# A change to a kernel

A Trainium2 kernel in raw Bass. Each change is traced through the code before it is run; then its result is given, and at the end why.

## The inputs

From the reference program:

~~~python
kernel_name = 'mk_adaln_d1_jaxref_r8_e1b811'
~~~

The reference program's inputs, by name, type and shape:

~~~text
L0_attn_embeddings: float32 [16, 256, 128]
L0_attn_guidance_trajectories: float32 [64, 128]
L0_ffn_wqkv: float32 [2, 128, 1536]
L0_ffn_q_scale: float32 [2, 64]
L0_ffn_k_scale: float32 [2, 64]
L0_ffn_wo: float32 [2, 512, 128]
L0_ffn_ln_g: float32 [2, 128]
L0_ffn_ln_b: float32 [2, 128]
L0_ffn_w1: float32 [2, 128, 682]
L0_ffn_b1: float32 [2, 682]
L0_ffn_w2: float32 [2, 341, 128]
L0_ffn_b2: float32 [2, 128]
L0_c: float32 [16, 128]
L0_wmod: float32 [128, 768]
~~~

## The kernel

This version passes the check below. Parts that the changes do not touch are left out, as marked.

~~~python
from contextlib import ExitStack
import concourse.bass as bass
from concourse import mybir
F32 = mybir.dt.float32
F32R = mybir.dt.float32r
BF16 = mybir.dt.bfloat16
I32 = mybir.dt.int32
ALU = mybir.AluOpType
ACT = mybir.ActivationFunctionType
AX_X = mybir.AxisListType.X
P = 128
SEQ = 256
TILES = 4
# ... lines 14 to 17 left out
HID_CHUNKS = [(0, 128), (128, 128), (256, HID - 256)]
GUIDES = 64
# ... lines 20 to 28 left out
N_ROWS = ROW_B1 + 6 * DEPTH
MOD_SA, MOD_CA, MOD_GA, MOD_SB, MOD_CB, MOD_GB = range(6)
FF, NEW, PROJ, STORE = "ff", "new", "proj", "store"
# ... lines 32 to 81 left out
def unit_of(i, slot, kind):
    if kind == NEW:
        return i if slot == 2 else i + 1
    if kind == PROJ:
        return i - 1 if slot < 2 else i
    if kind == "a":
        return i if slot == 3 else i - 1
    return i - 1
def runs(i, slot, step, turns):
    return not isinstance(i, int) or 0 <= unit_of(i, slot, step[0]) < turns
class BankTurns:
    def __init__(self, turns):
        self.turns = turns
# ... lines 95 to 97 left out
        for slot in range(4):
# ... lines 99 to 103 left out
    def before(self, i, key):
        count = 0
        for other in self.steps:
            if other == key:
                break
            if self.bank[other] == self.bank[key] and runs(i, other[0], other[1], self.turns):
                count += 1
        return count
    def whole(self, i, bank):
        return sum(self.bank[k] == bank and runs(i, k[0], k[1], self.turns) for k in self.steps)
    def of(self, i, slot, step, n=0):
# ... lines 115 to 117 left out
        if isinstance(i, int):
            return bank, sum(self.whole(j, bank) for j in range(-1, i)) + self.before(i, key)
        return bank, i * full + (self.whole(-1, bank) + self.whole(0, bank) - full + self.before(None, key))
def past(count):
    return not isinstance(count, int) or count > 0
def adaln_block(nc, x, traj, wqkv, q_scale, k_scale, wo, ln_g, ln_b, w1, b1, w2, b2, c, wmod,
                eye, masks, band, rotary, out):
    n_seq = x.shape[0]
    units = n_seq * SEQ // UNIT
    turns = units // 2
    bank_turns = BankTurns(turns)
    with ExitStack() as ctx:
        def sb(name, shape, dt=F32):
            return ctx.enter_context(nc.sbuf_tensor(name, shape, dt))
        def sem(name):
            return ctx.enter_context(nc.semaphore(name))
        dense = [ctx.enter_context(nc.psum_tensor(f"dense{k}", [P, 512], F32)) for k in range(DENSE_BANKS)]
        pair = [[ctx.enter_context(nc.psum_tensor(f"pair{k}{m}", [P, 512], F32)) for m in range(2)] for k in range(2)]
        mixed = ctx.enter_context(nc.psum_tensor("mixed", [P, 512], F32))
# ... lines 137 to 139 left out
        band_s = sb("band_s", [P, 2, SEQ])
        tables = sb("tables", [P, DEPTH, 2, 4, DH])
        three_halves = sb("three_halves", [P, 32])
        columns = sb("columns", [P, N_ROWS])
        guides = sb("guides", [GUIDES, P])
        dots_by = sb("dots_by", [P, GUIDES + P])
        mod = sb("mod", [P, 6, n_seq])
        gate_a = sb("gate_a", [P, n_seq, P])
        wq_hi, wq_lo = sb("wq_hi", [P, DEPTH, QKV], F32R), sb("wq_lo", [P, DEPTH, QKV], F32R)
        w1_hi, w1_lo = sb("w1_hi", [P, DEPTH, 2 * HID], F32R), sb("w1_lo", [P, DEPTH, 2 * HID], F32R)
        wo_s = sb("wo_s", [P, DEPTH, 4, P])
# ... lines 151 to 158 stand in the diff
        xn = sb("xn", [P, TILES, P])
        h_a = sb("h_a", [P, 2, SEQ])
        step_t = sb("step_t", [P, 2, SEQ])
# ... lines 162 to 168 stand in the diff
        squares = sb("squares", [P, 2, UNIT])
        space = sb("space", [P, 8 * UNIT])
        turned_c = space[:, 0:4 * UNIT].rearrange("p (t m n) -> p t m n", t=2, m=2)
        turned_s = space[:, 4 * UNIT:].rearrange("p (t m n) -> p t m n", t=2, m=2)
        gelu = space[:, 0:2 * UNIT].rearrange("p (c n) -> p c n", c=2)
        hidden = space[:, 2 * UNIT:5 * UNIT].rearrange("p (c n) -> p c n", c=3)
# ... lines 175 to 180 left out
        moments = sb("moments", [P, TILES, 6])
        mean_var = sb("mean_var", [P, TILES, 2])
        half, root, scratch = sb("half", [P, 32]), sb("root", [P, 32]), sb("scratch", [P, 32])
        half_f, root_f, scratch_f = sb("half_f", [P, 4]), sb("root_f", [P, 4]), sb("scratch_f", [P, 4])
        moments_f = sb("moments_f", [P, TILES, 6])
        mean_var_f = sb("mean_var_f", [P, TILES, 2])
# ... lines 187 to 205 left out
        sign = places[:, 1536:1536 + n_seq]
        const_in, w_in, wo_in, rows_in, table_in = sem("const_in"), sem("w_in"), sem("wo_in"), sem("rows_in"), sem("table_in")
        rows_cleared, setup_self = sem("rows_cleared"), sem("setup_self")
        setup_pe, setup_act, setup_dve, setup_pool = (
            sem("setup_pe"), sem("setup_act"), sem("setup_dve"), sem("setup_pool"))
        weights_ready = sem("weights_ready")
# ... lines 212 to 224 stand in the diff
        v_crossed = [[sem(f"v_crossed{s}{p}") for p in range(2)] for s in range(2)]
        turned, kept, scored, maxed = sem("turned"), sem("kept"), sem("scored"), sem("maxed")
        exped, flipped, flip_kept = sem("exped"), sem("flipped"), sem("flip_kept")
        mixed_full, mix_self, mix_normed = sem("mixed_full"), sem("mix_self"), sem("mix_normed")
        out_turned, out_kept, projected, attended = sem("out_turned"), sem("out_kept"), sem("projected"), sem("attended")
        def att(i, slot):
            return 1 - slot % 2, (0, 1, 1, 0)[slot], i * 4 + slot - 3
        def stream(slot):
            return slot % 2
        def ff(i, slot):
            return (0 if slot < 2 else 1), i * 4 + slot - 4, i * 4 + slot - 3
# ... lines 236 to 239 left out
        def proj(i, slot):
            return (1 if slot < 2 else 0), i * 4 + slot - 2
        def crossed_by(i, slot):
            return 32 * (i * 2 + (-1, 0, 0, 1)[slot])
        def bank(i, slot, step, n=0):
            return dense[bank_turns.of(i, slot, step, n)[0]]
        def filled_at(i, slot, step, n=0):
            b, before = bank_turns.of(i, slot, step, n)
            return filled[b], before + 1
        def read_at(i, slot, step, n=0):
            b, before = bank_turns.of(i, slot, step, n)
            return emptied[b], before + 1
        def read_before(i, slot, step, n=0):
            b, before = bank_turns.of(i, slot, step, n)
            return emptied[b], before
        def refilled(i, slot, step, n=0):
            return past(bank_turns.of(i, slot, step, n)[1])
        def empty(i, slot, step, n=0):
            return emptied[bank_turns.of(i, slot, step, n)[0]]
        def every_turn(eng, name, take, after_first=None):
            def turn(i):
                for slot in range(4):
                    for step in ORDER[name][slot]:
                        if runs(i, slot, step, turns):
# ... lines 264 to 268 left out
            with eng.Fori(1, turns - 1) as i:
                turn(i)
            turn(turns - 1)
            turn(turns)
        def rot(layer, t, which):
            row = tables[:, layer, t % 2, which, :].rearrange("p (o a b) -> p o a b", o=1, a=2)
            return row.broadcast_to([P, HEADS, 2, DH // 2])
# ... lines 276 to 284 stand in the diff
            def load_x(unit, s):
                at = unit * 4 + 2 * s
                seqs = x[bass.ds(at, 2)] if not isinstance(unit, int) else x[at:at + 2]
                sp.dma_start(x_in[s][:, :, :], seqs.rearrange("b (t p) d -> p (b t) d", p=P)).then_inc(x_loaded[s], 16)
            load_x(0, 0)
            sp.dma_start(eye_s[:, :], eye).then_inc(const_in, 16)
# ... lines 291 to 298 left out
            for row, rows in ((ROW_LN_G, ln_g), (ROW_LN_B, ln_b), (ROW_B2, b2)):
                sp.dma_start(vectors[row:row + DEPTH, :], rows).then_inc(rows_in, 16)
            for l in range(DEPTH):
                for m in range(2):
                    row = ROW_B1 + 6 * l + 3 * m
                    sp.dma_start(vectors[row:row + 2, :],
                                 b1[l, m * HID:m * HID + 2 * P].rearrange("(c p) -> c p", p=P)).then_inc(rows_in, 16)
                    sp.dma_start(vectors[row + 2:row + 3, 0:HID - 2 * P],
# ... lines 307 to 315 left out
            def store_result(i, slot):
                s = stream(slot)
                sp.wait_ge(*read_at(i, slot, (STORE, "turn")))
                at = (i - 1) * 4 + 2 * s
                seqs = out[bass.ds(at, 2)] if not isinstance(i, int) else out[at:at + 2]
                sp.dma_start(seqs.rearrange("b (t p) d -> p (b t) d", p=P), result).then_inc(stored, 16)
            def cross_values(i, slot, p):
                s = stream(slot)
                if runs(i, slot, (PROJ, "tile", 2 * p, 2), turns):
                    for t, half_ in ((2 * p, 1), (2 * p + 1, 0)):
                        sp.wait_ge(*read_at(i, slot, (PROJ, "tile", t, 2)))
                        rows = slice(WIN * half_, WIN * half_ + WIN)
                        sp.dma_start(v_cross[s][rows, p, :, :], v[s][rows, t, :, :]).then_inc(v_crossed[s][p], 16)
            def turn(i, last):
                for slot in range(4):
                    s = stream(slot)
                    cross_values(i, slot, 0)
                    if slot > 1:
                        if runs(i, slot, (STORE, "turn"), turns):
# ... lines 335 to 340 left out
            with sp.Fori(1, turns - 1) as i:
                turn(i, False)
            turn(turns - 1, True)
            turn(turns, True)
            sp.wait_ge(stored, 16 * (units + 1))
        @block.tensor
        def _(pe):
            def done(ins, i, slot, step, n=0):
                ins.then_inc(filled[bank_turns.of(i, slot, step, n)[0]], 1)
            def turn_four(to, rows):
                for k in range(4):
                    last = pe.transpose(to[:, k * P:(k + 1) * P], rows(k), eye_s[:, :])
                return last
# ... lines 354 to 366 left out
            for b in range(n_seq):
                to = pair[b // 8][b // 4 % 2]
# ... lines 369 to 372 left out
            def attention(i, slot, step):
                s, layer, before = att(i, slot)
# ... lines 375 to 384 left out
                if what == "turn":
# ... lines 386 to 390 left out
                    turn_four(banks[0], lambda k: qk[s][:, t, k * P:(k + 1) * P]).then_inc(turned, 1)
                    turn_four(banks[1], lambda k: qk[s][:, t, INNER + k * P:INNER + (k + 1) * P]).then_inc(turned, 1)
                elif what == "score":
# ... lines 394 to 397 left out
                    for hh in range(4):
                        for w in range(2):
                            for m in range(2):
                                rows = slice(DH * m, DH * (m + 1))
# ... lines 402 to 413 left out
                elif what == "flip":
                    for m in range(2):
                        pe.wait_ge(exped, 2 * tau + m + 1)
                        turn_four(banks[m], lambda k: probs[:, 2 * (t % 2) + m, k, :]).then_inc(flipped, 1)
                elif what == "mix":
                    for m in range(2):
# ... lines 420 to 422 left out
                        if t == 0 and m == 0:
                            if past(before):
                                pe.wait_ge(attended, before)
                        if m == 0:
                            if slot:
                                pe.wait_ge(*read_at(i, slot - 1, (PROJ, "tile", t, 2)))
                        if m == 0 and t % 2:
                            pe.wait_ge(v_crossed[s][t // 2], crossed_by(i, slot))
                        for hh in range(4):
                            head = 2 * hh + m
                            for w in range(2):
                                values = v_cross[s][:, t // 2, head, :] if (t % 2 and w == 0) else v[s][:, t, head, :]
                                last = pe.matmul((mixed, banks[1])[m][w * WIN:(w + 1) * WIN, hh * VW:(hh + 1) * VW],
# ... lines 436 to 438 left out
                elif what == "out":
                    pe.wait_ge(mix_normed, 2 * tau + 2)
                    turn_four(banks[0], lambda k: o_rows[:, t % 2, k * P:(k + 1) * P]).then_inc(out_turned, 1)
            def split_product(to, w_hi, w_lo, h_cols):
                pe.matmul(to, w_hi, h_hi[:, h_cols], start=True, stop=False)
# ... lines 444 to 458 stand in the diff
                        pe.wait_ge(*read_before(i, slot, step))
                    to = bank(i, slot, step)
                    done(turn_four(to, lambda k: hn[:, k * P:(k + 1) * P]), i, slot, step)
                elif what == "up":
                    at, n = HID_CHUNKS[step[2]]
                    if step[2] == 0:
                        pe.wait_ge(ff_lo, before + 1)
                    for m, base in enumerate((HID, 0)):
                        if refilled(i, slot, step, m):
                            pe.wait_ge(*read_before(i, slot, step, m))
                        to = bank(i, slot, step, m)
                        cols = slice(base + at, base + at + n)
                        done(split_product(to[0:n, :], w1_hi[:, layer, cols], w1_lo[:, layer, cols], slice(0, UNIT)),
                             i, slot, step, m)
                elif what == "down":
                    if refilled(i, slot, step):
                        pe.wait_ge(*read_before(i, slot, step))
                    to = bank(i, slot, step)
                    for k, (_, n) in enumerate(HID_CHUNKS):
                        pe.wait_ge(*read_at(i, slot, (FF, "up", k), 1))
                        last = pe.matmul(to[:, :], w2_s[0:n, layer, k, :], hidden[0:n, k, :], start=(k == 0), stop=(k == 2))
                    done(last, i, slot, step)
            def new_unit(i, slot, step):
                before = new(i, slot)
                what = step[1]
                if what == "turn":
# ... lines 485 to 487 left out
                    to = bank(i, slot, step)
                    done(turn_four(to, lambda k: xn[:, k, :]), i, slot, step)
                elif what == "dots":
                    pe.wait_ge(new_steps, before + 1)
                    for m in range(2):
                        if refilled(i, slot, step, m):
                            pe.wait_ge(*read_before(i, slot, step, m))
                        to = bank(i, slot, step, m)
                        for k in range(2):
                            j = 2 * m + k
                            last = pe.matmul(to[:, k * (GUIDES + P):(k + 1) * (GUIDES + P)],
# ... lines 499 to 501 left out
                elif what == "mix":
# ... lines 503 to 505 left out
                    to = bank(i, slot, step)
                    for b in range(2):
                        pe.matmul(to[0:GUIDES, b * SEQ:(b + 1) * SEQ], weighed[:, 2 * b, P + 1:P + 1 + GUIDES],
                                  band_s[:, 0, :], start=True, stop=False, skip_group_check=True)
                        last = pe.matmul(to[0:GUIDES, b * SEQ + P:(b + 1) * SEQ], weighed[:, 2 * b + 1, P + 1:P + 1 + GUIDES],
                                         band_s[:, 1, P:SEQ], start=False, stop=True, skip_group_check=True)
                    done(last, i, slot, step)
                elif what == "sum":
                    pe.wait_ge(*read_at(i, slot, (NEW, "mix")))
                    for m in range(2):
                        if refilled(i, slot, step, m):
                            pe.wait_ge(*read_before(i, slot, step, m))
                        to = bank(i, slot, step, m)
                        for k in range(2):
                            o = to[:, k * VS:k * VS + P + 1]
# ... lines 521 to 529 left out
                elif what == "stream":
# ... lines 531 to 533 left out
                    to = bank(i, slot, step)
                    done(turn_four(to, lambda k: xn[:, k, :]), i, slot, step)
            def projections(i, slot, step):
                layer, before = proj(i, slot)
# ... lines 538 to 540 left out
                if t == 0 and m == 0:
                    pe.wait_ge(qkv_lo, before + 1)
# ... lines 543 to 549 left out
                to = bank(i, slot, step)
# ... lines 551 to 554 left out
            def take(i, slot, step):
                if step[0] == "a":
                    attention(i, slot, step)
                elif step[0] == FF:
                    feed_forward(i, slot, step)
                elif step[0] == NEW:
                    new_unit(i, slot, step)
                elif step[0] == PROJ:
                    projections(i, slot, step)
                elif step == (STORE, "turn"):
# ... lines 565 to 567 left out
                    to = bank(i, slot, step)
                    done(turn_four(to, lambda k: hn[:, k * P:(k + 1) * P]), i, slot, step)
            def after_first():
                for t in range(TILES):
                    pe.wait_ge(*read_at(0, 3, (PROJ, "tile", t, 2)))
            every_turn(pe, "pe", take, after_first)
        @block.scalar
        def _(act):
            act.wait_ge(const_in, 64)
            act.activation(crow, crow, ACT.Silu).then_inc(setup_act, 1)
            def attention(i, slot, step):
                s, layer, before = att(i, slot)
                if step[1] in ("project", "mix", "unit"):
# ... lines 581 to 584 left out
                if what == "turn":
# ... lines 586 to 589 left out
                    act.activation(q_t[:, t % 2, :, :], banks[0][:, :].rearrange("p (k n) -> p k n", k=4),
                                   ACT.Copy).then_inc(kept, 1)
                    act.wait_ge(turned, 2 * tau + 2)
                    cols = slice(0, P) if t % 2 else slice(P, 2 * P)
                    act.activation(k_t[:, :, cols], banks[1][:, :].rearrange("p (k n) -> p k n", k=4),
                                   ACT.Copy).then_inc(kept, 1)
                elif what == "score":
                    for m in range(2):
# ... lines 598 to 601 left out
                        for hh in range(4):
                            last = act.activation(probs[:, ring, hh, :], banks[m][:, hh * P:(hh + 1) * P], ACT.Exp,
                                                  bias=neg_max[:, ring, hh:hh + 1], scale=1.0)
                        last.then_inc(exped, 1)
                elif what == "flip":
                    for m in range(2):
                        act.wait_ge(flipped, 2 * tau + m + 1)
                        if past(2 * tau + m - 3):
                            act.wait_ge(mixed_full, 2 * tau + m - 3)
                        act.activation(probs_t[:, 2 * (t % 2) + m, :, :],
                                       banks[m][:, :].rearrange("p (k n) -> p k n", k=4), ACT.Copy).then_inc(flip_kept, 1)
                elif what == "out":
                    act.wait_ge(out_turned, tau + 1)
                    if past(before):
# ... lines 616 to 633 stand in the diff
                                   bias=columns[:, ROW_LN_B + layer:ROW_LN_B + layer + 1]).then_inc(empty(i, slot, step), 1)
                    act.activation(spare_a[:, 0:1], three_halves[:, 0:1], ACT.Gelu)
                elif what == "up":
                    chunk = step[2]
                    n = HID_CHUNKS[chunk][1]
                    act.wait_ge(*filled_at(i, slot, step, 0))
                    src = bank(i, slot, step, 0)
                    if chunk == 0 and slot > 1 and runs(i, slot, (PROJ, "split"), turns):
                        act.wait_ge(added, 8 * (proj(i, slot)[1] + 1))
                    if chunk == 2:
                        act.wait_ge(*read_at(i, slot, (FF, "up", 0), 1))
                    row = ROW_B1 + 6 * layer + 3 + chunk
                    act.activation(gelu[0:n, chunk % 2, :], src[0:n, :], ACT.Gelu, bias=columns[0:n, row:row + 1],
                                   scale=1.0).then_inc(empty(i, slot, step, 0), 1)
                    if chunk == 2:
                        act.activation(spare_a[:, 1:2], three_halves[:, 0:1], ACT.Exp)
            def new_unit(i, slot, step):
                before = new(i, slot)
                what = step[1]
                if what in ("turn", "stream"):
                    act.wait_ge(*filled_at(i, slot, step))
                    src = bank(i, slot, step)
                    add, scale = (MOD_SA, MOD_CA) if what == "turn" else (MOD_SB, MOD_CB)
                    to = h_a if what == "turn" else y_new[1 - stream(slot)]
# ... lines 658 to 666 stand in the diff
                        act.wait_ge(*filled_at(i, slot, step, m))
                        src = bank(i, slot, step, m)
                        for k in range(2):
                            j = 2 * m + k
                            at = k * (GUIDES + P) + GUIDES
                            last = act.activation(weighed[:, j, 0:P], src[:, at:at + P], ACT.Square,
                                                  accum_out=col[:, SS, j:j + 1])
                    last.then_inc(new_squares, 1)
                elif what == "sims":
                    act.wait_ge(new_sims, before + 1)
                    act.activation(col[:, TANH, :], col[:, MAG, :], ACT.Tanh, scale=2.0)
                    for j in range(TILES):
                        at = (j % 2) * (GUIDES + P)
                        last = act.activation(expd[:, j, :], bank(i, slot, (NEW, "dots"), j // 2)[:, at:at + GUIDES], ACT.Exp,
                                              scale=col[:, F_SIM, j:j + 1], bias=col[:, BIAS, j:j + 1],
                                              accum_out=col[:, SUM_E, j:j + 1])
                    last.then_inc(new_exp, 1)
                elif what == "mix":
                    act.wait_ge(*filled_at(i, slot, step))
                    src = bank(i, slot, step)
                    act.activation(guide_mix, src[0:GUIDES, :], ACT.Copy).then_inc(empty(i, slot, step), 1)
# ... lines 688 to 702 stand in the diff
                    src = bank(i, slot, step)
                    if m < 2:
                        if past(2 * tau + m - 1):
                            act.wait_ge(summed, 2 * tau + m - 1)
                        last = act.activation(squares[:, m, :], src[:, :], ACT.Square)
                        if m in COS_ON_POOL:
                            if past(2 * tau + m - 3):
                                act.wait_ge(added, 2 * tau + m - 3)
                            last = act.activation(turned_c[:, t % 2, m, :], src[:, :], ACT.Copy)
                        last.then_inc(squared, 1)
                    else:
                        heads = src[:, :].rearrange("p (h d) -> p h d", h=HEADS)
                        act.activation(v[s][:, t, :, 0:DH], heads, ACT.Copy).then_inc(empty(i, slot, step), 1)
            def take(i, slot, step):
                if step[0] == "a":
                    attention(i, slot, step)
                elif step[0] == FF:
                    feed_forward(i, slot, step)
                elif step[0] == NEW:
                    new_unit(i, slot, step)
                elif step[0] == PROJ:
                    projections(i, slot, step)
# ... lines 725 to 732 stand in the diff
        def _(dve):
            class Chain:
                def __init__(self, sem_, base):
                    self.sem, self.count = sem_, base
                def done(self, ins, fixed=False):
                    ins.then_inc(self.sem, 1)
                    self.count = self.count + 1
                    dve.wait_ge(self.sem, self.count)
                    if fixed:
                        dve.tensor_copy(spare[:, :], three_halves[:, 0:1])
            def rsqrt_seed(root_, half_, ins_sem):
                dve.tensor_scalar(root_.bitcast(I32), half_.bitcast(I32), -0.5, RSQRT_SEED, ALU.mult, ALU.add).then_inc(ins_sem, 1)
# ... lines 745 to 750 left out
            own.done(dve.tensor_reduce(g_half, gnorm, AX_X, ALU.add))
            own.done(dve.tensor_scalar(g_half, g_half, 1e-16, 0.5, ALU.max, ALU.mult))
            own.done(dve.tensor_scalar(g_root.bitcast(I32), g_half.bitcast(I32), -0.5, RSQRT_SEED, ALU.mult, ALU.add))
            for _ in range(3):
                own.done(dve.tensor_tensor(g_tmp, g_root, g_root, ALU.mult))
                own.done(dve.tensor_tensor(g_tmp, g_tmp, g_half, ALU.mult))
                own.done(dve.tensor_scalar(g_tmp, g_tmp, -1.0, 1.5, ALU.mult, ALU.add))
# ... lines 758 to 765 left out
            dve.tensor_copy(columns[:, :], pair[1][0][:, 0:N_ROWS])
            dve.wait_ge(setup_pe, 4)
            own.done(dve.tensor_copy(mod[:, :, :], pair[1][1][:, 0:6 * n_seq].rearrange("p (m s) -> p m s", m=6)))
            for row in (MOD_CA, MOD_CB):
                dve.tensor_scalar(mod[:, row, :], mod[:, row, :], 1.0, None, ALU.add)
            for row in (MOD_GA, MOD_GB):
                gate = mod[:, row, :]
# ... lines 773 to 775 left out
                own.done(dve.scalar_tensor_tensor(gate, sign, -1.0, gate, ALU.add, ALU.mult))
            dve.tensor_copy(gate_wide, mod[:, MOD_GA, :].rearrange("p (s o) -> p s o", o=1)
                            .broadcast_to([P, n_seq, P])).then_inc(setup_dve, 1)
            def finish_setup(part):
                if part == 0:
# ... lines 781 to 788 left out
                    dve.tensor_tensor(wq_lo[:, :, :], stage_q, wq_hi[:, :, :].bitcast(F32),
                                      ALU.subtract).then_inc(weights_ready, 1)
                else:
                    dve.wait_ge(setup_dve, 4)
                    dve.tensor_tensor(w1_lo[:, :, :], stage_1, w1_hi[:, :, :].bitcast(F32),
                                      ALU.subtract).then_inc(weights_ready, 1)
# ... lines 795 to 800 left out
                                  .broadcast_to([P, 4 * HEADS, DH]), ALU.mult).then_inc(qk_ready, 1)
            def attention(i, slot, step):
                s, layer, before = att(i, slot)
                what = step[1]
                if what == "unit":
                    unit_length(s, before, 1)
# ... lines 807 to 814 stand in the diff
                if what == "score":
                    for m in range(2):
                        dve.wait_ge(scored, 2 * tau + m + 1)
                        dve.tensor_reduce(neg_max[:, 2 * (t % 2) + m, :],
                                          pair[t % 2][m][:, :].rearrange("p (k n) -> p k n", k=4), AX_X, ALU.max,
                                          negate=True).then_inc(maxed, 1)
                elif what == "mix":
                    for m in range(2):
                        heads = (mixed, pair[t % 2][1])[m][:, 0:4 * VW].rearrange("p (k n) -> p k n", k=4)
# ... lines 824 to 832 left out
            def layer_stats(src, moments_, mean_var_, half_, root_, chain, seeded):
                for j in range(TILES):
                    last = dve.bn_stats(moments_[:, j, :], src(j))
                chain.done(last, fixed=True)
                for j in range(TILES):
                    last = dve.bn_aggr(mean_var_[:, j, :], moments_[:, j, :])
                chain.done(last)
                chain.done(dve.tensor_scalar(half_, mean_var_[:, :, 1], 1e-5, 0.5, ALU.add, ALU.mult))
                rsqrt_seed(root_, half_, seeded)
            def normalise(to, src, mean_var_, root_):
                for j in range(TILES):
                    last = dve.tensor_scalar(to(j), src(j), mean_var_[:, j, 0:1], root_[:, j:j + 1], ALU.subtract, ALU.mult)
                return last
            def feed_forward(i, slot, step):
                layer, before, _ = ff(i, slot)
                what = step[1]
                if what == "stats":
                    dve.wait_ge(*filled_at(i, slot, step))
                    src = bank(i, slot, step)
                    layer_stats(lambda j: src[:, j * P:(j + 1) * P], moments_f, mean_var_f, half_f[:, :], root_f[:, :],
                                Chain(ff_self, 3 * before), ff_seeded)
                elif what == "norm":
                    dve.wait_ge(ff_rooted, before + 1)
                    dve.wait_ge(stored, 16 * (max(store(i, slot), store(i, 2)) + 1) if isinstance(i, int)
                                else 16 * (store(i, max(slot, 2)) + 1))
                    src = bank(i, slot, (FF, "stats"))
                    normalise(lambda j: hn[:, j * P:(j + 1) * P], lambda j: src[:, j * P:(j + 1) * P],
                              mean_var_f, root_f).then_inc(empty(i, slot, (FF, "stats")), 1)
                elif what == "hi":
                    if slot > 1 and runs(i, slot, (PROJ, "split"), turns):
                        dve.wait_ge(*filled_at(i, slot, (PROJ, "tile", TILES - 1, 2)))
                    dve.wait_ge(*read_at(i, slot, (FF, "norm")))
                    dve.tensor_copy(h_hi[:, :], hn[:, :]).then_inc(ff_hi, 1)
                elif what == "up":
                    chunk = step[2]
                    n = HID_CHUNKS[chunk][1]
                    dve.wait_ge(*read_at(i, slot, step, 0))
                    dve.wait_ge(*filled_at(i, slot, step, 1))
                    src = bank(i, slot, step, 1)
                    row = ROW_B1 + 6 * layer + chunk
                    dve.scalar_tensor_tensor(hidden[0:n, chunk, :], src[0:n, :], columns[0:n, row:row + 1],
                                             gelu[0:n, chunk % 2, :], ALU.add, ALU.mult).then_inc(empty(i, slot, step, 1), 1)
                elif what == "down":
# ... lines 876 to 884 stand in the diff
                s = 1 - stream(slot)
                unit = unit_of(i, slot, NEW)
                what = step[1]
                base = NEW_SELF * before
                if what == "stats":
                    dve.wait_ge(x_loaded[s], 16 * (unit + 1))
                    layer_stats(lambda j: x_in[s][:, j, :], moments, mean_var, half_n[:, :], root_n[:, :],
                                Chain(new_self, base), new_seeded)
                elif what == "turn":
                    dve.wait_ge(new_rooted, 3 * before + 1)
                    if slot == 3 and runs(i, 2, step, turns):
                        dve.wait_ge(*filled_at(i, 2, (NEW, "stream")))
                    elif isinstance(i, int) and i == 0:
                        dve.wait_ge(*filled_at(-1, 3, (NEW, "stream")))
                    normalise(lambda j: xn[:, j, :], lambda j: x_in[s][:, j, :], mean_var, root_n).then_inc(new_normed, 1)
                elif what == "dots":
# ... lines 901 to 904 left out
                    for m in range(2):
                        src = bank(i, slot, step, m)
                        dots = src[:, 0:2 * (GUIDES + P)].rearrange("p (k n) -> p k n", k=2)[:, :, 0:GUIDES]
# ... lines 908 to 919 left out
                elif what == "weights":
# ... lines 921 to 927 left out
                    for m in range(2):
                        src = bank(i, slot, (NEW, "dots"), m)
                        steps = src[:, 0:2 * (GUIDES + P)].rearrange("p (k n) -> p k n", k=2)[:, :, GUIDES:]
                        dve.tensor_tensor(weighed[:, 2 * m:2 * m + 2, 0:P], steps,
                                          col[:, CN, 2 * m:2 * m + 2].rearrange("p (j o) -> p j o", o=1)
                                          .broadcast_to([P, 2, P]), ALU.mult).then_inc(empty(i, slot, (NEW, "dots"), m), 1)
                    dve.tensor_tensor(weighed[:, :, P + 1:], expd, col[:, CW, :].rearrange("p (j o) -> p j o", o=1)
                                      .broadcast_to([P, TILES, GUIDES]), ALU.mult).then_inc(new_weighed, 1)
                elif what == "gate":
                    own = Chain(new_self, base + 12)
                    for m in range(2):
                        dve.wait_ge(*filled_at(i, slot, (NEW, "sum"), m))
                        src = bank(i, slot, (NEW, "sum"), m)
                        last = dve.tensor_scalar(col[:, WS, 2 * m:2 * m + 2],
                                                 src[:, 0:2 * VS].rearrange("p (k n) -> p k n", k=2)[:, :, P],
# ... lines 943 to 945 left out
                    for j in range(TILES):
                        m, k = j // 2, j % 2
                        at = unit * 4 + 2 * s + j // 2
                        gate = gate_a[:, at, :] if isinstance(i, int) else \
                            gate_a[:, bass.ds(at, 1), :].rearrange("p o d -> p (o d)")
                        src = bank(i, slot, (NEW, "sum"), m)
                        last = dve.scalar_tensor_tensor(xn[:, j, :], src[:, k * VS:k * VS + P], col[:, RWS, j:j + 1],
                                                        gate, ALU.mult, ALU.mult)
                        if k:
                            last.then_inc(empty(i, slot, (NEW, "sum"), m), 1)
                    dve.wait_ge(*read_at(i, slot, (NEW, "sum"), 1))
                    own.done(dve.tensor_tensor(flat(x_in[s]), flat(x_in[s]), flat(xn), ALU.add))
# ... lines 958 to 960 left out
                elif what == "stream":
                    dve.wait_ge(new_rooted, 3 * before + 3)
                    normalise(lambda j: xn[:, j, :], lambda j: x_in[s][:, j, :], mean_var, root_n).then_inc(new_normed, 1)
            def projections(i, slot, step):
                layer, before = proj(i, slot)
                s = stream(slot)
                what = step[1]
                if what == "keep":
                    if runs(i, slot, (STORE, "turn"), turns):
# ... lines 970 to 977 stand in the diff
                        return
                    tau = 4 * before + t
                    halves = bank(i, slot, step)[:, :].rearrange("p (h a b) -> p h a b", h=HEADS, a=2)
                    if past(2 * tau + m - 3):
                        dve.wait_ge(added, 2 * tau + m - 3)
                    dve.wait_ge(squared, 2 * tau + m + 1)
                    if m not in COS_ON_POOL:
                        dve.tensor_tensor(turned_c[:, t % 2, m, :].rearrange("p (h a b) -> p h a b", h=HEADS, a=2),
                                          halves, rot(layer, t, 2 * m), ALU.mult)
                    dve.tensor_tensor(turned_s[:, t % 2, m, :].rearrange("p (h a b) -> p h a b", h=HEADS, a=2),
                                      halves[:, :, ::-1, :], rot(layer, t, 2 * m + 1),
                                      ALU.mult).then_inc(empty(i, slot, step), 1)
                    dve.tensor_reduce(q_norm[:, 16 * (t % 2) + 8 * m:16 * (t % 2) + 8 * m + 8],
                                      squares[:, m, :].rearrange("p (h d) -> p h d", h=HEADS), AX_X,
                                      ALU.add).then_inc(summed, 1)
# ... lines 993 to 998 left out
                elif what == "unit":
                    unit_length(s, before, step[2])
            def take(i, slot, step):
                if step[0] == "a":
                    attention(i, slot, step)
                elif step[0] == FF:
                    feed_forward(i, slot, step)
                elif step[0] == NEW:
                    new_unit(i, slot, step)
                    if isinstance(i, int) and i < 0 and step[1] in ("turn", "weights"):
                        finish_setup(("turn", "weights").index(step[1]))
                elif step[0] == PROJ:
                    projections(i, slot, step)
                elif step == (STORE, "turn"):
                    dve.wait_ge(*filled_at(i, slot, step))
                    src = bank(i, slot, step)
                    dve.tensor_tensor(hn[:, :], src[:, :], flat(x_mid[stream(slot)]), ALU.add).then_inc(
                        empty(i, slot, step), 1)
            every_turn(dve, "dve", take)
        @block.gpsimd
# ... lines 1019 to 1025 stand in the diff
            for l in range(DEPTH):
                for m in range(2):
                    scale = scales_s[:, l, m, :].rearrange("p (o a b) -> p o a b", o=1, a=2)
                    for half_turn in range(2):
                        which = 2 * m + half_turn
                        by = scale[:, :, ::-1, :] if half_turn else scale
# ... lines 1032 to 1036 left out
            def newton(root_, half_, scratch_, threes, base_sem, base, done_sem):
                count = base
                for k in range(3):
                    for n, (to, a, b, op) in enumerate(((scratch_, root_, root_, ALU.mult), (scratch_, scratch_, half_, ALU.mult),
                                                        (scratch_, threes, scratch_, ALU.subtract),
                                                        (root_, root_, scratch_, ALU.mult))):
                        ins = pool.tensor_tensor(to, a, b, op)
                        if (k, n) == (2, 3):
                            ins.then_inc(done_sem, 1)
# ... lines 1046 to 1052 left out
            def take(i, slot, step):
                s = stream(slot)
                if step == (FF, "stats"):
                    before = ff(i, slot)[1]
                    pool.wait_ge(ff_seeded, before + 1)
                    newton(root_f[:, :], half_f[:, :], scratch_f[:, :], three_halves[:, 0:4], ff_newton, NEWTON * before,
                           ff_rooted)
                elif step == (FF, "hi"):
                    before = ff(i, slot)[1]
                    pool.wait_ge(ff_hi, before + 1)
                    pool.tensor_tensor(h_lo[:, :], hn[:, :], h_hi[:, :].bitcast(F32), ALU.subtract).then_inc(ff_lo, 1)
                elif step in ((NEW, "stats"), (NEW, "dots"), (NEW, "again")):
                    roots = 3 * new(i, slot) + ("stats", "dots", "again").index(step[1])
                    pool.wait_ge(new_seeded, roots + 1)
                    newton(root_n[:, :], half_n[:, :], scratch_n[:, :], three_halves[:, 0:4], new_newton, NEWTON * roots,
                           new_rooted)
                elif step == (NEW, "steps"):
                    pool.wait_ge(*read_at(i, slot, (NEW, "turn")))
                    pool.tensor_tensor(step_t[:, :, 0:SEQ - 1], h_a[:, :, 1:SEQ], h_a[:, :, 0:SEQ - 1],
                                       ALU.subtract).then_inc(new_steps, 1)
                elif step[0] == PROJ:
# ... lines 1074 to 1080 stand in the diff
                        if m in COS_ON_POOL:
                            pool.wait_ge(squared, 2 * tau + m + 1)
                            raw = turned_c[:, t % 2, m, :].rearrange("p (h a b) -> p h a b", h=HEADS, a=2)
                            pool.tensor_tensor(raw, raw, rot(layer, t, 2 * m), ALU.mult).then_inc(cosine_part, 1)
                            pool.wait_ge(cosine_part, len(COS_ON_POOL) * tau + COS_ON_POOL.index(m) + 1)
                        pool.wait_ge(summed, 2 * tau + m + 1)
                        pool.tensor_tensor(qk[s][:, t, m * INNER:(m + 1) * INNER], turned_c[:, t % 2, m, :],
                                           turned_s[:, t % 2, m, :], ALU.add).then_inc(added, 1)
# ... lines 1089 to 1093 left out
def shape_constants(np):
# ... lines 1095 to 1097 left out
    own, before = j <= i, j >= i
# ... lines 1099 to 1105 left out
    band = np.zeros((SEQ, SEQ), np.float32)
    for pos in range(1, SEQ):
# ... lines 1108 to 1110 left out
    band = band.reshape(2, P, SEQ).transpose(1, 0, 2)
    half = np.arange(0, DH, 2, dtype=np.float32)
    pos = np.arange(SEQ, dtype=np.float32)
    freqs = pos[:, None] * (np.float32(1) / np.float32(10000.0) ** (half / np.float32(DH)))[None, :]
    base = (half + 0.4 * DH) / (1.4 * DH)
    xpos = base[None, :] ** ((pos - SEQ // 2) / (WIN // 2))[:, None]
# ... lines 1117 to 1139 left out
~~~

## The check

Each version is built for the chip and then run in the instruction-level simulator with its race detector on. The run must end, and the outputs must be finite and agree with the reference within bounds. A version can fail by a data race, a semaphore race, a deadlock, NaN or inf, wrong values, a read of memory that it has not written, or a refusal by the build. The simulator fills memory that was never written with NaN and refuses most reads of bytes that still belong to an earlier tile. The race detector takes semaphore waits and drains, with what follows from them, as order. Queue order serves between TensorE's matmuls and transposes, except in the row-tile case below; on another engine it does not order a compute instruction's write after an earlier compute instruction's read, whatever the distance. It also counts as data races, when nothing orders them, two engines on one PSUM bank and 32-partition quadrant, reads included; two matmuls from different row tiles of one tiling mode into one bank and quadrant; and two Pool instructions in which different Q7 cores both read or both write the same 16 partitions, the cores being counted from each operand's start partition. A wait on an engine's compute instruction covers its earlier compute instructions. Most reads of SBUF or PSUM bytes last written under another tensor's name are refused, padding included.

## Change 1, to the kernel above

~~~diff
--- before.py
+++ after.py
@@ -151,8 +151,8 @@
         w2_s = sb("w2_s", [P, DEPTH, 3, P])
         x_in = [sb(f"x_in{s}", [P, TILES, P]) for s in range(2)]
         x_mid = [sb(f"x_mid{s}", [P, TILES, P]) for s in range(2)]
-        y_new = [sb(f"y_new{s}", [P, 2, SEQ]) for s in range(2)]
-        y_t = [sb(f"y_t{s}", [P, 2, SEQ]) for s in range(2)]
+        y_new = [sb(f"y_new{s}", [P, 2, SEQ + 1]) for s in range(2)]
+        y_t = [sb(f"y_t{s}", [P, 2, SEQ + 1]) for s in range(2)]
         qk = [sb(f"qk{s}", [P, TILES, 2 * INNER]) for s in range(2)]
         v = [sb(f"v{s}", [P, TILES, HEADS, VW]) for s in range(2)]
         v_cross = [sb(f"v_cross{s}", [P, 2, HEADS, VW]) for s in range(2)]
@@ -162,7 +162,6 @@
         weighed = sb("weighed", [P, TILES, WEIGHED])
         guide_mix = h_a[0:GUIDES, :, :].rearrange("p a b -> p (a b)")
         expd = xn[:, 0:2, :].rearrange("p t (k n) -> p (t k) n", k=2)
-        shifted = sb("shifted", [P, 2, SEQ])
         hn = sb("hn", [P, UNIT])
         result = hn[:, :].rearrange("p (t d) -> p t d", t=TILES)
         h_hi, h_lo = sb("h_hi", [P, UNIT], F32R), sb("h_lo", [P, UNIT], F32R)
@@ -212,13 +211,13 @@
         filled = [sem(f"filled{k}") for k in range(DENSE_BANKS)]
         emptied = [sem(f"emptied{k}") for k in range(DENSE_BANKS)]
         x_loaded, x_used, stored = [sem("x_loaded0"), sem("x_loaded1")], [sem("x_used0"), sem("x_used1")], sem("stored")
-        ff_shifted, ff_self, ff_seeded, ff_rooted = sem("ff_shifted"), sem("ff_self"), sem("ff_seeded"), sem("ff_rooted")
+        ff_self, ff_seeded, ff_rooted = sem("ff_self"), sem("ff_seeded"), sem("ff_rooted")
         ff_newton, new_newton, qk_newton = sem("ff_newton"), sem("new_newton"), sem("qk_newton")
         ff_hi, ff_lo = sem("ff_hi"), sem("ff_lo")
         new_self, new_seeded, new_rooted, new_normed = sem("new_self"), sem("new_seeded"), sem("new_rooted"), sem("new_normed")
         new_steps, new_squares, new_exp = sem("new_steps"), sem("new_squares"), sem("new_exp")
         new_sims, new_weighed = sem("new_sims"), sem("new_weighed")
-        qkv_shifted, qkv_hi, qkv_lo = sem("qkv_shifted"), sem("qkv_hi"), sem("qkv_lo")
+        qkv_hi, qkv_lo = sem("qkv_hi"), sem("qkv_lo")
         squared, summed, cosine_part, added = sem("squared"), sem("summed"), sem("cosine_part"), sem("added")
         qk_self, qk_seeded, qk_rooted, qk_ready = sem("qk_self"), sem("qk_seeded"), sem("qk_rooted"), sem("qk_ready")
         final_scaled = sem("final_scaled")
@@ -276,9 +275,16 @@
         ROW_LOADS = 3 + 4 * DEPTH
         def flat(tile):
             return tile[:, :, :].rearrange("p a b -> p (a b)")
-        def of_seq(row, unit, s, b):
+        def of_seq(row, unit, s, b, dims=slice(0, P)):
             at = unit * 4 + 2 * s + b
-            return mod[:, row, at:at + 1] if isinstance(unit, int) else mod[:, row, bass.ds(at, 1)]
+            return mod[dims, row, at:at + 1] if isinstance(unit, int) else mod[dims, row, bass.ds(at, 1)]
+        HALVES = (slice(0, P // 2), 0), (slice(P // 2, P), 1)
+        def at_token(tile, dims, late):
+            return tile[dims, :, late:late + SEQ]
+        def shifted(tile):
+            return tile[:, :, 0:SEQ]
+        def by_seq(tile):
+            return tile.rearrange("p (b n) -> p b n", b=2)
         block = ctx.enter_context(nc.Block())
         @block.sync
         def _(sp):
@@ -444,15 +450,15 @@
                 pe.matmul(to, w_hi, h_lo[:, h_cols], start=False, stop=False)
                 return pe.matmul(to, w_lo, h_hi[:, h_cols], start=False, stop=True)
             def feed_forward(i, slot, step):
-                layer, before, _ = ff(i, slot)
+                layer, before, att_upto = ff(i, slot)
                 what = step[1]
                 if what == "stats":
-                    pe.wait_ge(ff_shifted, before + 1)
+                    pe.wait_ge(attended, att_upto)
                     if refilled(i, slot, step):
                         pe.wait_ge(*read_before(i, slot, step))
                     to = bank(i, slot, step)
-                    done(turn_four(to, lambda k: flat(shifted)[:, k * P:(k + 1) * P]),
-                         i, slot, step)
+                    y = y_t[stream(slot)]
+                    done(turn_four(to, lambda k: y[:, k // 2, (k % 2) * P:(k % 2 + 1) * P]), i, slot, step)
                 elif what == "norm":
                     pe.wait_ge(*read_at(i, slot, (FF, "stats")))
                     if refilled(i, slot, step):
@@ -616,18 +622,10 @@
                         act.wait_ge(projected, before)
                     act.activation(o_t[:, :, t * P:(t + 1) * P], banks[0][:, :].rearrange("p (k n) -> p k n", k=4),
                                    ACT.Copy).then_inc(out_kept, 1)
-            def shift(src, done_sem):
-                act.activation(shifted[0:P // 2, :, :], src[0:P // 2, :, :], ACT.Copy)
-                act.activation(shifted[P // 2:P, :, 1:SEQ], src[P // 2:P, :, 0:SEQ - 1], ACT.Copy).then_inc(done_sem, 1)
             def feed_forward(i, slot, step):
-                layer, before, att_upto = ff(i, slot)
+                layer, before, _ = ff(i, slot)
                 what = step[1]
-                if what == "stats":
-                    act.wait_ge(attended, att_upto)
-                    act.wait_ge(qkv_lo, min(proj(i, slot)[1] + slot // 2, 4 * turns) if isinstance(i, int)
-                                else proj(i, slot)[1] + slot // 2)
-                    shift(y_t[stream(slot)], ff_shifted)
-                elif what == "norm":
+                if what == "norm":
                     act.wait_ge(*filled_at(i, slot, step))
                     src = bank(i, slot, step)
                     act.activation(hn[:, :], src[:, :], ACT.Identity, scale=columns[:, ROW_LN_G + layer:ROW_LN_G + layer + 1],
@@ -658,9 +656,10 @@
                     if what == "stream" and slot == 3 and runs(i, slot, ("a", "project"), turns):
                         act.wait_ge(attended, att(i, slot)[2] + 1)
                     for b in range(2):
-                        last = act.activation(to[:, b, :], src[:, b * SEQ:(b + 1) * SEQ], ACT.Identity,
-                                              scale=of_seq(scale, unit_of(i, slot, NEW), 1 - stream(slot), b),
-                                              bias=of_seq(add, unit_of(i, slot, NEW), 1 - stream(slot), b))
+                        for dims, late in (HALVES if what == "stream" else ((slice(0, P), 0),)):
+                            last = act.activation(to[dims, b, late:late + SEQ], src[dims, b * SEQ:(b + 1) * SEQ], ACT.Identity,
+                                                  scale=of_seq(scale, unit_of(i, slot, NEW), 1 - stream(slot), b, dims),
+                                                  bias=of_seq(add, unit_of(i, slot, NEW), 1 - stream(slot), b, dims))
                     last.then_inc(empty(i, slot, step), 1)
                 elif what == "dots":
                     for m in range(2):
@@ -688,15 +687,7 @@
             def projections(i, slot, step):
                 layer, before = proj(i, slot)
                 s = stream(slot)
-                if step[1] == "split":
-                    if slot < 2:
-                        act.wait_ge(*read_at(i, slot, (FF, "down")))
-                    elif slot == 3:
-                        act.wait_ge(*read_at(i, 2, (NEW, "stream")))
-                    elif isinstance(i, int) and i == 0:
-                        act.wait_ge(*read_at(-1, 3, (NEW, "stream")))
-                    shift((y_t if slot < 2 else y_new)[s], qkv_shifted)
-                elif step[1] == "tile":
+                if step[1] == "tile":
                     t, m = step[2:]
                     tau = 4 * before + t
                     act.wait_ge(*filled_at(i, slot, step))
@@ -725,8 +716,9 @@
                 elif step == (STORE, "scale"):
                     act.wait_ge(*read_at(i, slot, (FF, "down")))
                     for b in range(2):
-                        last = act.activation(hn[:, b * SEQ:(b + 1) * SEQ], y_t[stream(slot)][:, b, :], ACT.Copy,
-                                              scale=of_seq(MOD_GB, i - 1, stream(slot), b))
+                        for dims, late in HALVES:
+                            last = act.activation(hn[dims, b * SEQ:(b + 1) * SEQ], y_t[stream(slot)][dims, b, late:late + SEQ],
+                                                  ACT.Copy, scale=of_seq(MOD_GB, i - 1, stream(slot), b, dims))
                     last.then_inc(final_scaled, 1)
             every_turn(act, "act", take)
         @block.vector
@@ -807,8 +799,10 @@
                     return
                 if what == "project":
                     dve.wait_ge(projected, before + 1)
-                    dve.tensor_tensor(flat(y_t[s]), flat((y_t if layer else y_new)[s]), mixed[:, :],
-                                      ALU.add).then_inc(attended, 1)
+                    for dims, late in HALVES:
+                        last = dve.tensor_tensor(at_token(y_t[s], dims, late), at_token((y_t if layer else y_new)[s], dims, late),
+                                                 by_seq(mixed[dims, :]), ALU.add)
+                    last.then_inc(attended, 1)
                     return
                 t = step[2]
                 tau = before * 4 + t
@@ -876,9 +870,10 @@
                     dve.wait_ge(*filled_at(i, slot, step))
                     src = bank(i, slot, step)
                     row = ROW_B2 + layer
-                    stream_y = flat(y_t[stream(slot)])
-                    dve.scalar_tensor_tensor(stream_y, src[:, :], columns[:, row:row + 1], stream_y, ALU.add,
-                                             ALU.add).then_inc(empty(i, slot, step), 1)
+                    for dims, late in HALVES:
+                        y = at_token(y_t[stream(slot)], dims, late)
+                        last = dve.scalar_tensor_tensor(y, by_seq(src[dims, :]), columns[dims, row:row + 1], y, ALU.add, ALU.add)
+                    last.then_inc(empty(i, slot, step), 1)
             NEW_SELF = 3 + 1 + 6 + 2 + 3 + 3
             def new_unit(i, slot, step):
                 before = new(i, slot)
@@ -970,8 +965,15 @@
                         dve.wait_ge(*read_at(i, slot, (STORE, "turn")))
                     dve.tensor_copy(flat(x_mid[s]), flat(x_in[s])).then_inc(x_used[s], 1)
                 elif what == "split":
-                    dve.wait_ge(qkv_shifted, before + 1)
-                    dve.tensor_copy(h_hi[:, :], flat(shifted)).then_inc(qkv_hi, 1)
+                    if slot < 2:
+                        dve.wait_ge(*read_at(i, slot, (FF, "down")))
+                    elif slot == 3:
+                        dve.wait_ge(*read_at(i, 2, (NEW, "stream")))
+                    elif isinstance(i, int) and i == 0:
+                        dve.wait_ge(*read_at(-1, 3, (NEW, "stream")))
+                    if slot == 2 and runs(i, 1, step, turns):
+                        dve.wait_ge(*filled_at(i, 1, (PROJ, "tile", TILES - 1, 2)))
+                    dve.tensor_copy(by_seq(h_hi[:, :]), shifted((y_t if slot < 2 else y_new)[s])).then_inc(qkv_hi, 1)
                 elif what == "tile":
                     t, m = step[2:]
                     if m == 2:
@@ -1019,7 +1021,9 @@
         def _(pool):
             for s in range(2):
                 pool.memset(v[s][:, :, :, DH:VW], 1.0)
-            pool.memset(shifted[:, :, 0:1], 0.0)
+            for s in range(2):
+                for y in (y_new[s], y_t[s]):
+                    pool.memset(y[:, :, 0:1], 0.0)
             pool.memset(step_t[:, :, SEQ - 1:SEQ], 0.0)
             pool.wait_ge(table_in, 64)
             pool.tensor_copy(mask_h[:, :, :, :], masks_s.rearrange("p t (o n) -> p t o n", o=1).broadcast_to([P, 2, 4, P]))
@@ -1074,7 +1078,8 @@
                     layer, before = proj(i, slot)
                     if step[1] == "split":
                         pool.wait_ge(qkv_hi, before + 1)
-                        pool.tensor_tensor(h_lo[:, :], flat(shifted), h_hi[:, :].bitcast(F32), ALU.subtract).then_inc(qkv_lo, 1)
+                        pool.tensor_tensor(by_seq(h_lo[:, :]), shifted((y_t if slot < 2 else y_new)[s]),
+                                           by_seq(h_hi[:, :].bitcast(F32)), ALU.subtract).then_inc(qkv_lo, 1)
                     elif step[1] == "tile":
                         t, m = step[2:]
                         tau = 4 * before + t
~~~

### Trace

1. The diff, in order.
 - `y_new` and `y_t` grow from SEQ to SEQ + 1 columns, and the `shifted` buffer goes.
 - Semaphores `ff_shifted` and `qkv_shifted` go.
 - `of_seq` gains `dims`. `HALVES`, `at_token`, `shifted()` and `by_seq` are added.
 - PE `stats` waits on `attended` and transposes `y_t` directly.
 - ACT loses `shift`, its FF `stats` body and its `split` body. Its `stream` and store `scale` steps write or read by halves.
 - DVE `project` and `down` go by halves. DVE `split` takes over ACT's waits, adds one on `filled`, and reads y.
 - Pool memsets column 0 of four tensors, and its `split` reads y.

2. Layout. Partitions 0-63 hold token n at column n, and partitions 64-127 hold it at column n + 1. `shifted(tile)` takes columns 0..255. The lower half gets tokens 0..255; the upper half gets the zero column and then tokens 0..254. The removed `shift` produced exactly this, with its column 0 memset to zero. PE `stats` uses `(k % 2) * P` within sequence `k // 2`, so k = 3 reads columns 128..255 of sequence 1: the same values. Lower column 256 is never written; `at_token` with late = 0 stops at 255, so it is never read. The values agree.

3. Operands. `project` has shapes 64 x 2 x 256 on all three, starting at 0 or 64, with one PSUM input (`mixed`). `down` has one PSUM input, and `columns[dims, ...]` and y start in the same quadrant. ACT's scale and bias use the same `dims`. For `turn`, `dims` is all 128 with late 0, which fits `h_a`'s 256 columns. Pool operands start at partition 0. SBUF use falls by about 2 KiB per partition. Nothing here is illegal by the printed rules.

4. Does Pool's memset of lower column 0 race with ACT `stream` or DVE `project`, which write those bytes? ACT's stream waits `filled`, PE's transpose follows `new_normed`, DVE waits `new_rooted`, and Pool increments that after the memsets. A wait covers the earlier Pool instructions. `y_t` is first written later on the same chain. Readers of the upper zero column stand behind it too.

5. RAW on `y_new` by DVE `split`. At slot 3, `read_at(i, 2, (NEW, "stream"))` names the ACT write of `y_new[1 - 0]`, which is stream 1. Slot 2 at i = 0 waits for turn -1, slot 3, which wrote `y_new[0]`. Slot 2 at i = 1 has no such wait. But FF runs in slots 0 and 1 there (unit 0), and DVE `hi` waits `read_at(i, slot, (FF, "norm"))`, an ACT instruction after the slot 3 stream of i = 0. The same holds for a middle turn and for turns - 1; at i = turns the slot 2 projection does not run. Pool follows by `qkv_hi`.

6. RAW on `y_t`. At slots 0 and 1 `split` waits `read_at(..., (FF, "down"))`, incremented on the second half, which covers the first. PE `stats` at i = 1, slot 1 waits `attended` >= 2. Attention of slot 0 has index 4 - 3 = 1, so its finish gives 2, and it writes `y_t[1]`, the stream read. Slot 0 waits 1, from slot 3 of turn 0. Both match.

7. WAR on y. `down` rewrites `y_t` only after PE's stats chain. Pool's `split` read ends in `qkv_lo`, which PE tiles wait for; the next `project` of that stream uses their results. ACT's slot 3 stream waits `attended` >= 4i + 1, the project that last reads `y_new[0]`. ACT's slot 2 stream overwrites `y_new[1]`, last read by slot 0's project. ACT formerly waited `attended` itself. Now slot 1's `norm` waits `filled`, PE's `norm` follows PE `stats`, and that waits 4i - 2, slot 0's project. The chain closes.

8. ACT's removed waits also guarded `space`: `turned_c` shares bytes with `gelu` and `hidden`. ACT's tile step still waits `filled`. PE's tiles follow `qkv_lo`, thus `qkv_hi`, thus the DVE `split` after `down`. So PE's reads of `hidden` and DVE's reads of `gelu` are finished. The removed `qkv_lo` wait in ACT `stats` guarded the shared buffer, which is gone.

9. WAR on `h_hi` and `h_lo` at `split`. Slots 0 and 1: DVE has waited `filled` of the last up chunk, m = 1, covering PE's reads. Slot 2: the readers are slot 1's tiles, covered by the new `filled_at(i, 1, (PROJ, "tile", TILES - 1, 2))`; at i = 0 there are none. Slot 3 for i >= 1: slot 2's `hi` waits the last tile, and DVE `up` waits the FF readers.

10. Slot 3 at i = 0 is different: FF in slot 2 has unit -1 and does not run, so slot 2's projection tiles are the last readers. ACT formerly stood behind them by its own `filled` wait on tile (3, 2). Now DVE has `read_at(0, 2, (NEW, "stream"))`. This covers the tiles if PE or ACT takes `stream` after them in slot 2. `stream` is the last of a long chain of NEW steps, so that is likely, but `ORDER` is left out and this remains a residual doubt.

11. Could the new waits deadlock? DVE previously waited `qkv_shifted`, which ACT incremented after the same `down`, `stream` and slot 1 tile events. PE's `attended` wait was likewise implied by `ff_shifted`. So every new wait was already implied. Each of these semaphores keeps its incrementing engines and total order. ACT's `stats` and `split` steps become empty, and bank counts come from unchanged steps.

12. Store `scale` reads `at_token` columns into plain token order in `hn`, after `down` finished, so the output is unshifted as before.

13. Weighing: values, shapes and orders close on printed lines, save step 10, whose order is unseen. The riskiest new access is DVE's write of `h_hi` at slot 2 while slot 1's tiles could still read it, closed by the new `filled_at` wait. The forecast is a pass, with a data race on `h_hi` in the first turn as the leading alternative.

Verdict before the run: it passes the check (chance of passing: 80 in 100).

### Result

The version passed the check.

## Why change 1 passed

A near version failed with a data race:

~~~text
RaceCondition: Serialization hazard (Pool instruction with Q7 core 4 writing SBUF partitions 64-79 then Pool instruction with Q7 core 0 writing SBUF partitions 64-79): the earlier instruction is Pool instruction #6 and engine Pool is only synchronized with Pool instructions through #4 when the current instruction issues; two Q7 cores both reading, or both writing, the same 16 SBUF partitions at the same time can corrupt data and hang the Pool engine (seen on trn2 hardware). Make the Pool engine wait for the earlier instruction's completion before it issues the current one.
Earlier instruction:
[cut]
~~~

From that version to this one:

~~~diff
--- before.py
+++ after.py
@@ -1024,5 +1024,5 @@
             for s in range(2):
                 for y in (y_new[s], y_t[s]):
-                    pool.memset(y[P // 2:P, :, 0:1], 0.0)
+                    pool.memset(y[:, :, 0:1], 0.0)
             pool.memset(step_t[:, :, SEQ - 1:SEQ], 0.0)
             pool.wait_ge(table_in, 64)
~~~

The place most easily broken is the Pool memset of the new zero column. Only partitions 64-127 need it, since the lower half puts token 0 in column 0. The passing line is `pool.memset(y[:, :, 0:1], 0.0)`: its operand starts at partition 0, as do its neighbours `pool.memset(v[s][:, :, :, DH:VW], 1.0)` and `pool.memset(step_t[:, :, SEQ - 1:SEQ], 0.0)`, so each Q7 core keeps the same 16 partitions throughout.

The near version wrote `y[P // 2:P, :, 0:1]`. Counted from start partition 64, core 0 writes 64-79; in an operand starting at 0, core 4 does. The message names core 4 and then core 0 on 64-79, with Pool synchronized only through #4 while the earlier instruction is #6. The message does not print the pair; likely it is a memset from partition 0 (a `v` or earlier setup one) followed by the first half-height one. The rule comes from the check and the message.

The full-height memset also clears lower column 0, which ACT `stream` or DVE `project` later overwrites. `newton` increments `new_rooted` on Pool after the memsets, DVE waits for it, and PE and ACT follow through `new_normed` and `filled`.

On a chip. No chip run of this version is shown, and a pass in the simulator leaves that open.

The trace in hindsight. The forecast was right, but the deciding risk was touched only in step 3: "Pool operands start at partition 0". That is true of the memsets and closes the core overlap, though the trace never named the Q7 rule. Step 4 rightly closes the extra write to lower column 0. Step 13 named the `h_hi` write at slot 2 as the riskiest access instead.

Step 11 holds. DVE `split`'s slot 2 wait on `filled_at(i, 1, (PROJ, "tile", TILES - 1, 2))` replaces order that came through ACT's own tile step; the printed loop `for slot in range(4):` takes ACT's slot 1 steps before its slot 2 steps, whatever `ORDER` holds within a slot, so the old `qkv_shifted` chain already implied it.

Step 10 rested on the left-out `ORDER`; the pass settles its doubt for the simulator.

To carry over. When a Pool instruction is added on part of the partitions, count its Q7 cores from the operand's start partition and compare them with neighbouring Pool instructions that no wait separates.
